# A change to a kernel

A Trainium2 kernel in raw Bass. Each change is traced through the code before it is run; then its result is given, and at the end why.

## The inputs

From the reference program:

~~~python
kernel_name = 'mk_xattn_ffn_d4_seqx_r8_1cff67'
~~~

The reference program's inputs, by name, type and shape:

~~~text
x: float32 [2, 256, 512]
ctx_4096: float32 [2, 512, 512]
mask_BxSxS2_ff0: float32 [2, 256, 512]
mask_SxS2_bk0: bool [256, 512]
L0_xattn_wq: float32 [512, 4096]
L0_xattn_wk: float32 [512, 1024]
L0_xattn_wv: float32 [512, 1024]
L0_xattn_wo: float32 [4096, 512]
L0_ffn_w12: float32 [1024, 512]
L0_ffn_b12: float32 [1024]
L0_ffn_w3: float32 [512, 512]
L0_ffn_b3: float32 [512]
L1_xattn_Wq: float32 [1536, 512]
L1_xattn_Wk: float32 [384, 512]
L1_xattn_Wv: float32 [384, 512]
L1_xattn_Wo: float32 [512, 1536]
L1_ffn_W_base: float32 [512, 512]
L1_ffn_b_base: float32 [512]
L1_ffn_W_router: float32 [8, 512]
L1_ffn_b_router: float32 [8]
L1_ffn_lora_A: float32 [8, 512, 16]
L1_ffn_lora_B: float32 [8, 16, 512]
L2_xattn_Wq: float32 [512, 4096]
L2_xattn_Wk: float32 [512, 512]
L2_xattn_Wv: float32 [512, 512]
L2_xattn_Wo: float32 [4096, 512]
L2_ffn_A: float32 [64, 16, 512]
L2_ffn_B: float32 [64, 512, 16]
L2_ffn_Wr: float32 [64, 512]
L3_xattn_w_q: float32 [512, 512]
L3_xattn_w_k: float32 [128, 512]
L3_xattn_w_v: float32 [128, 512]
L3_xattn_w_out: float32 [512, 512]
L3_ffn_W1: float32 [2048, 512]
L3_ffn_b1: float32 [2048]
L3_ffn_W2: float32 [512, 2048]
L3_ffn_b2: float32 [512]
~~~

## The kernel

This version passes the check below. Parts that the changes do not touch are left out, as marked.

~~~python
from contextlib import ExitStack
import numpy as np
import concourse.bass as bass
from concourse import mybir
ALU = mybir.AluOpType
ACT = mybir.ActivationFunctionType
AX = mybir.AxisListType
F32 = mybir.dt.float32
F32R = mybir.dt.float32r
BF16 = mybir.dt.bfloat16
U8 = mybir.dt.uint8
P = 128
B, SQ, SK, D = 2, 256, 512, 512
T = B * SQ
C = B * SK
DK = D // P
TT = T // P
HG = 4
NEG = -3.0e38
F32_MAX = 3.4028234663852886e38
MAGIC = 12582912.0
FFN_H = 2048
KB = 1024
class Layer:
    def __init__(self, name, groups, hd, self_keys, kv_every, rope):
        self.name, self.groups, self.hd, self.kv_every, self.rope = name, groups, hd, kv_every, rope
        self.self_keys = self_keys
        self.keys = SK + (SQ if self_keys else 0)
        self.kt = self.keys // P
        self.parts = 3 if self_keys else 2
        self.early = 2
        self.kv_tiles = 3 * self.parts
        self.kv_hi = 2 * self.parts
        self.pieces = [(0, 4), (4, 2)] if self_keys else [(0, 4)]
        self.scale = float(hd) ** -0.5
# ... lines 36 to 38 left out
TILES = 2 * B * HG
UNITS = B * HG
PIPE = TILES + 4
# ... lines 42 to 44 left out
def program(nc, A, out):
    ctx = ExitStack()
    with ctx:
# ... lines 48 to 50 left out
        def at(name, shape, dt, kb):
            return nc.alloc_sbuf_tensor_at(name, shape, dt, offset=base + int(kb * KB))
        def sem(name):
            return ctx.enter_context(nc.semaphore(name))
# ... lines 55 to 58 left out
        W = {"q": [at("wq_hi", [P, 4, 512], F32R, 64), at("wq_lo", [P, 4, 512], F32R, 72)],
# ... lines 60 to 63 left out
        RAW = {"q": raw_big, "o": raw_big, "kv": raw_kv}
# ... lines 65 to 71 left out
        nmax = at("nmax", [P, TILES], F32, 116.8125)
        rsum = at("rsum", [P, TILES], F32, 116.875)
        rinv = at("rinv", [P, TILES], F32, 116.9375)
# ... lines 75 to 83 left out
            def take(name, shape, dt):
                nonlocal o
                size = int(np.prod(shape[1:])) * 4
                a = at(f"{l.name}_{name}", shape, dt, o)
                o += size / KB
                return a
# ... lines 90 to 99 left out
        SP = {l.name: attention_space(l) for l in (L0, L1, L2)}
# ... lines 101 to 139 left out
        HT = FFN_H // P
# ... lines 141 to 170 left out
        ps_s = ctx.enter_context(nc.psum_tensor("ps_s", [P, 4, 512], F32))
        ps_t = [ctx.enter_context(nc.psum_tensor(f"ps_t{i}", [P, 512], F32)) for i in range(3)]
        ps_o = ctx.enter_context(nc.psum_tensor("ps_o", [P, 512], F32))
# ... lines 174 to 186 left out
        g_full = sem("gemm_tile_full")
        g_hi = sem("gemm_tile_hi_out")
        g_free = sem("gemm_tile_out")
        s_link = sem("dve_chain")
        s_plink = sem("pool_chain")
        s_ra = sem("rotated")
        s_S = sem("scores_ready")
        s_max = sem("max_ready")
        s_exp = sem("probs_ready")
        s_rec = sem("sum_inverse_ready")
        s_scl = [sem("even_probs_normalised"), sem("odd_probs_normalised")]
        s_T = sem("probs_turned")
        s_thi = sem("turned_hi_out")
        s_tlo = sem("turned_lo_out")
        s_pv = sem("attention_out_ready")
        s_ohi = sem("attention_out_hi")
        s_olo = sem("attention_out_lo")
        s_rot = sem("rotation_parts")
        s_swap = sem("halves_swapped")
        s_qk = sem("rotated_operand_ready")
        s_nat = [sem("even_rows_in"), sem("odd_rows_in")]
        s_out = sem("stored")
        class Start:
            def __init__(self, g, hi, tile, piece, unit, q, kv, o):
                self.g, self.hi, self.tile, self.piece, self.unit = g, hi, tile, piece, unit
                self.q, self.kv, self.o = q, kv, o
        counts = {n: 0 for n in ("g", "hi", "tile", "piece", "unit", "q", "kv", "o")}
        START = {}
        def phase(name, **adds):
            START[name] = Start(**counts)
            for k, v in adds.items():
                counts[k] += v
        def attention_counts(l):
            n = l.groups
            kv = n // l.kv_every
            parts = B * (2 if l.self_keys else 1)
            phase(l.name, g=8 * n + 2 * kv * parts, hi=4 * n + kv * parts, tile=n * TILES,
                  piece=n * TILES * len(l.pieces) + kv * parts, unit=n * UNITS, q=n, kv=kv, o=n)
# ... lines 225 to 240 left out
        def passes(pe, o, a, b, start, stop):
            pe.matmul(o, a[0], b[0], start=start, stop=False)
            pe.matmul(o, a[0], b[1], start=False, stop=False)
            return pe.matmul(o, a[1], b[0], start=False, stop=stop)
        def planes(t, *index):
            return [p[index] for p in t]
        def load(sp, role, n, src, before, parts=P, cols=512, tiles=4):
            if before is not None:
                sp.wait_ge(w_rdy[before[0]], before[1] * 8)
            sp.dma_start(RAW[role][0:parts, 0:tiles, 0:cols], src).then_inc(w_in[role], 16)
        def split(pool, role, n, used, piece, parts=P, cols=512):
            if piece == 0:
                pool.wait_ge(w_in[role], n * 16 + 16)
                if used is not None:
                    pool.wait_ge(g_full, used)
            w = RAW[role][0:parts, piece, 0:cols]
            hi = W[role][0][0:parts, piece, 0:cols]
            lo = W[role][1][0:parts, piece, 0:cols]
            pool.tensor_tensor(hi, w, one[0:parts, 0:1].to_broadcast([parts, cols]), ALU.mult).then_inc(w_rdy[role], 1)
            pool.wait_ge(w_rdy[role], n * 8 + (2 * piece + 1))
            pool.tensor_tensor(lo, w, hi.bitcast(F32), ALU.subtract).then_inc(w_rdy[role], 1)
        def split_all(pool, role, n, used, parts=P, cols=512):
            for piece in range(4):
                split(pool, role, n, used, piece, parts, cols)
        class Norm:
            def __init__(self, i):
                self.i, self.c = i, START[f"ln{i}"]
            def dve(self, e, link):
                if self.c.g:
                    e.wait_ge(g_free, self.c.g)
                for t in range(TT - 1 if self.c.g else 0, TT):
                    last = e.bn_stats(st[:, t, :], x[:, t, :])
                link(last)
                for t in range(TT):
                    last = e.bn_aggr(mv[:, t, :], st[:, t, :])
                link(last)
                e.tensor_scalar(veps[:, :], mv[:, :, 1], 1e-5, None, ALU.add).then_inc(s_ve, 1)
                e.wait_ge(s_rstd, self.i + 1)
                if self.i:
                    e.wait_ge(g_full, self.c.g)
                for t in range(TT):
                    e.tensor_scalar(xn[:, t, :], x[:, t, :], mv[:, t, 0:1], rstd[:, t:t + 1],
                                    ALU.subtract, ALU.mult).then_inc(s_xn, 1)
                turn_dve(e, self.c.g, self.c.hi, xT, turn_banks)
            def pool(self, e):
                e.wait_ge(s_ve, self.i + 1)
                e.tensor_tensor(rstd[:, :], veps[:, :], mhalf[:, :], ALU.pow).then_inc(s_rstd, 1)
            def pe(self, e):
                e.wait_ge(s_xn, TT * (self.i + 1))
                turn_pe(e, xn, self.c.g, turn_banks)
            def act(self, e):
                turn_act(e, self.c.g, self.c.hi, xT, turn_banks)
        def banks_at(g):
            return [ring[(g + d) % 4] for d in range(4)]
        def turn_pe(e, src, g, banks):
            for d in range(4):
                if g + d > 3:
                    e.wait_ge(g_free, g + d - 3)
                for t in range(TT):
                    mm = e.transpose(banks[d][:, t * P:(t + 1) * P], src[:, t, d * P:(d + 1) * P], ident[:, :])
                mm.then_inc(g_full, 1)
        def hi_act(e, dst, src, g, scale=1.0):
            e.wait_ge(g_full, g + 1)
            e.activation(dst, src, ACT.Copy, scale=scale).then_inc(g_hi, 1)
        def lo_dve(e, dst, hi, src, hin, scale=1.0):
            e.wait_ge(g_hi, hin + 1)
            if scale == 1.0:
                e.tensor_tensor(dst, src, hi.bitcast(F32), ALU.subtract).then_inc(g_free, 1)
                return
            e.scalar_tensor_tensor(out=dst, in0=src, scalar=scale, in1=hi.bitcast(F32),
                                   op0=ALU.mult, op1=ALU.subtract).then_inc(g_free, 1)
        def turn_act(e, g, hi, dst, banks):
            for d in range(4):
                hi_act(e, dst[0][:, d, :], banks[d][:, :], g + d)
        def turn_dve(e, g, hi, dst, banks):
            for d in range(4):
                lo_dve(e, dst[1][:, d, :], dst[0][:, d, :], banks[d][:, :], hi + d)
        class Job:
            def __init__(self, n, kind, g, i, own, end):
                self.n, self.kind, self.g, self.i, self.own, self.end = n, kind, g, i, own, end
                self.width = SQ if own else 512
                self.hi = self.rope = self.stage = None
        ORDER = {
            "l0": ["k1 o0 o1 v1 o2 o3 q0 k0 q1 v0 q2 q3"],
            "l1": ["k1 K1 o0 v1 V1 o1 o2 o3 q0 k0 K0 q1 v0 V0 q2 q3"],
            "l2": ["k1 K1 o0 v1 V1 o1 o2 o3 q0 q1 q2 q3", "o0 o1 o2 o3 q0 q1 k0 K0 q2 v0 V0 q3"],
        }
        FIRST = {"l0": "q0 q1 q2 q3 k0 v0", "l1": "q0 k0 K0 q1 v0 V0 q2 q3", "l2": "q0 k0 K0 q1 v0 V0 q2 q3"}
        class Attention:
            def __init__(self, l, A, first_before, free=None):
                self.free = free
                self.l, self.s, self.c = l, SP[l.name], START[l.name]
                self.wkv, self.wq, self.wo = A[l.name + "_wkv"], A[l.name + "_wq"], A[l.name + "_wo"]
                self.first_before = first_before
                self.kvs = l.groups // l.kv_every
                self.N = l.groups * TILES
                self.place()
            def place(self):
                l = self.l
                self.jobs, self.parts, self.ended, self.values = [], {}, {}, {}
                def job(name, g, slots):
                    kind, i = name[0].lower(), int(name[1])
                    j = Job(len(self.jobs), kind, g, i, name[0].isupper(), slots[-1])
                    self.jobs.append(j)
                    for part, k in enumerate(slots):
                        self.parts.setdefault(k, []).append((j, part))
                    self.ended.setdefault(j.end, []).append(j)
                    if kind == "v":
                        self.values.setdefault(j.end + 1, []).append(j)
                first = FIRST[l.name].split()
                self.begin = -len(first)
                for n, name in enumerate(first):
                    job(name, 0, [self.begin + n] * 4)
                for g in range(l.groups):
                    order = ORDER[l.name][g % l.kv_every].split()
                    per = len(order) * 4 // TILES
                    kv = g // l.kv_every
                    for n, name in enumerate(order):
                        own = {"q": g + 1, "o": g - 1}.get(name[0], kv + (name[1] == "0"))
                        last = l.groups if name[0] in "qo" else self.kvs
                        if 0 <= own < last:
                            job(name, own, [g * TILES + (4 * n + part) // per for part in range(4)])
                n = self.N
                job("o0", l.groups - 1, [n - 2, n - 2, n - 1, n - 1])
# ... lines 365 to 384 left out
                assert len(self.jobs) == 8 * l.groups + 2 * self.kvs * B * (2 if l.self_keys else 1)
            def full(self, j):
                return self.c.g + j.n + 1
            def bank(self, j):
                return (ring[3], ps_t[2][:, :])[j.n % 2]
            def unit_at(self, k):
                return (k - 5) // 2 if k % 2 and 0 <= k - 5 < self.N else None
            def turned(self, tile):
                return self.c.piece + self.piece[tile, len(self.l.pieces) - 1] + 1
            def scores_out(self, k):
                return ring[k % 2] if self.l.rope else \
                    ps_s[:, :, :].rearrange("p a n -> p (a n)")[:, 768 * (k % 2):768 * (k % 2) + 768]
            def key_at(self, k, kk):
                if k % 2 == 0 or not self.l.self_keys:
                    return kk * P
                return kk * P + SQ if kk < 4 else (kk - 4) * P
            def q_planes(self, g):
                return self.s.q[g % 2]
            def o_planes(self, u, hd):
                hh, b = u % HG, u // HG % B
                return [a[0:hd, hh, b * SQ:(b + 1) * SQ] for a in self.s.q[u // UNITS % 2]]
            def qk_tile(self, j, plane):
                hd, sp = self.l.hd, self.s
                if j.kind == "q":
                    return sp.q[j.g % 2][plane][0:hd, j.i, :]
                return sp.k[plane][0:hd, j.i, SK:SK + SQ] if j.own else sp.k[plane][0:hd, j.i, 0:SK]
            def v_tile(self, j, plane):
                lo, hi = (4, 6) if j.own else (0, 4)
                return self.s.v[plane][:, j.i, lo:hi, 0:self.l.hd]
            def v_turned(self, j):
                return ps_t[self.v_piece[j.n] % 2][:, 0:j.width].rearrange("p (t d) -> p t d", d=P)[:, :, 0:self.l.hd]
            def raw_before(self, g):
                return ("q", self.c.q + 1) if g == 0 else ("o", self.c.o + g)
            def sp_first(self, e):
                l, c = self.l, self.c
                load(e, "q", c.q, self.wq[0], self.first_before, cols=HG * l.hd)
                load(e, "kv", c.kv, self.wkv[0], ("kv", c.kv) if c.kv else None, cols=2 * l.hd)
            def sp(self, e):
                l, c = self.l, self.c
                for g in range(l.groups):
                    before = self.raw_before(g)
                    if g + 1 < l.groups:
                        load(e, "q", None, self.wq[g + 1], before, cols=HG * l.hd)
                        before = ("q", c.q + g + 2)
                    kv = g // l.kv_every
                    if g % l.kv_every == 0 and kv + 1 < self.kvs:
                        load(e, "kv", None, self.wkv[kv + 1], ("kv", c.kv + kv + 1), cols=2 * l.hd)
                    load(e, "o", None, self.wo[g], before, parts=l.hd)
            def pool_first(self, e):
                l, c = self.l, self.c
                split_all(e, "kv", c.kv, self.free["kv"], cols=2 * l.hd)
                for piece in range(2):
                    split(e, "q", c.q, self.free["q"], piece, cols=HG * l.hd)
            def pool_second(self, e):
                for piece in range(2, 4):
                    split(e, "q", self.c.q, None, piece, cols=HG * self.l.hd)
            def pool(self, e):
                l, c, sp = self.l, self.c, self.s
                def next_q(g, piece):
                    if g + 1 < l.groups:
                        split(e, "q", c.q + g + 1, self.full(self.find["q", g, 3, False]), piece, cols=HG * l.hd)
                def next_kv(g, piece):
                    kv = g // l.kv_every
                    if g % l.kv_every == 0 and kv + 1 < self.kvs:
                        split(e, "kv", c.kv + kv + 1, self.full(self.find["v", kv, 1, l.self_keys]), piece, cols=2 * l.hd)
                def own_o(g, piece):
                    used = self.full(self.find["o", g - 1, 3, False]) if g else c.g
                    split(e, "o", c.o + g, used, piece, parts=l.hd)
# ... lines 453 to 461 left out
                for k in self.slots:
                    for j in self.ended.get(k - 1, ()):
                        if j.rope is not None:
                            r = j.rope
                            e.wait_ge(g_free, self.full(j))
                            e.wait_ge(s_rot, r + 1)
                            e.tensor_tensor(sp.ra[:, r % 2, :], sp.ra[:, r % 2, :], sp.rb[:, r % 2, :], ALU.add)\
                                .then_inc(s_ra, 1)
                    g, s = k // TILES, k % TILES
                    if not 0 <= k < self.N:
# ... lines 472 to 484 left out
            def pe(self, e):
                l, c, sp = self.l, self.c, self.s
                hd = l.hd
                def operand_ready(j):
                    if j.rope is not None:
                        e.wait_ge(s_qk, j.rope + 1)
                    else:
                        e.wait_ge(g_free, self.full(j))
                def project(j, part):
                    o = self.bank(j)
# ... lines 495 to 523 left out
                def scores(k):
# ... lines 525 to 535 left out
                    if k >= 2:
                        e.wait_ge(s_max if l.rope else s_exp, c.tile + k - 1)
                    at = self.key_at(k, 0)
                    mm = passes(e, o[:, at:at + SK], q, planes(sp.k, slice(0, hd), b, slice(0, SK)), True, True)
                    if l.self_keys:
                        if k >= 1:
                            e.wait_ge(s_exp, c.tile + k)
                        at = self.key_at(k, 4)
                        mm = passes(e, o[:, at:at + SQ], q, planes(sp.k, slice(0, hd), b, slice(SK, SK + SQ)), True, True)
                    mm.then_inc(s_S, 1)
                def take_turn_bank(p):
                    if p >= 2:
                        e.wait_ge(s_tlo, c.piece + p - 1)
                    return ps_t[p % 2]
                def turn(k):
                    e.wait_ge(s_scl[k % 2], (c.tile + k) // 2 + 1)
                    for m, (k0, nk) in enumerate(l.pieces):
                        o = take_turn_bank(self.piece[k, m])
                        for kk in range(nk):
                            at = self.key_at(k, k0 + kk)
                            mm = e.transpose(o[:, kk * P:(kk + 1) * P], sp.p[:, k % 3, at:at + P], ident[:, :])
                        mm.then_inc(s_T, 1)
                def turn_values(j):
                    o = take_turn_bank(self.v_piece[j.n])
                    e.wait_ge(g_free, self.full(j))
                    for t in range(j.width // P):
                        mm = e.transpose(o[:, t * P:t * P + hd], xn[0:hd, j.stage % 4, t * P:(t + 1) * P], ident[0:hd, 0:hd])
                    mm.then_inc(s_T, 1)
                def attend(u):
                    b = u // HG % B
                    if u % UNITS % HG == 0 and u // UNITS % l.kv_every == 0:
                        for own in range(2 if l.self_keys else 1):
                            j = self.find["v", u // UNITS // l.kv_every, b, own == 1]
                            e.wait_ge(s_tlo, c.piece + self.v_piece[j.n] + 1)
                    e.wait_ge(s_tlo, self.turned(2 * u + 1))
                    if u >= 1:
                        e.wait_ge(s_olo, c.unit + u)
                    for kk in range(l.kt):
                        mm = passes(e, ps_o[0:hd, 0:SQ], planes(sp.v, slice(None), b, kk, slice(0, hd)),
                                    planes(sp.pt[u % 2], slice(None), kk, slice(None)), kk == 0, kk == l.kt - 1)
                    mm.then_inc(s_pv, 1)
                for k in self.slots:
                    if 0 <= k < self.N:
# ... lines 579 to 587 left out
            def act(self, e):
                l, c, sp = self.l, self.c, self.s
                hd = l.hd
                def turned_hi(k):
                    u, qt = k // 2, k % 2
                    if qt == 0 and u >= 2:
                        e.wait_ge(s_pv, c.unit + u - 1)
                    for m, (k0, nk) in enumerate(l.pieces):
                        p = self.piece[k, m]
                        e.wait_ge(s_T, c.piece + p + 1)
                        e.activation(sp.pt[u % 2][0][:, k0:k0 + nk, qt * P:(qt + 1) * P],
                                     ps_t[p % 2][:, 0:nk * P].rearrange("p (k q) -> p k q", q=P), ACT.Copy).then_inc(s_thi, 1)
                for k in self.slots:
                    if 0 <= k - 3 < self.N:
                        turned_hi(k - 3)
                    if 0 <= k - 1 < self.N and k % 2:
                        e.wait_ge(s_rec, c.tile + k)
                        pr = sp.p[:, (k - 1) % 3, :]
                        e.activation(pr, pr, ACT.Copy, scale=rinv[:, (k - 1) % TILES:(k - 1) % TILES + 1]).then_inc(s_scl[0], 1)
                    for j in self.values.get(k, ()):
                        e.wait_ge(s_T, c.piece + self.v_piece[j.n] + 1)
                        e.activation(self.v_tile(j, 0), self.v_turned(j), ACT.Copy).then_inc(s_thi, 1)
                    if 0 <= k < self.N:
                        i = k % TILES
                        e.wait_ge(s_max, c.tile + k + 1)
                        e.activation(sp.p[:, k % 3, :], sp.p[:, k % 3, :] if l.rope else self.scores_out(k), ACT.Exp,
                                     bias=nmax[:, i:i + 1], scale=-1.0 if l.rope else 1.0,
                                     accum_out=rsum[:, i:i + 1]).then_inc(s_exp, 1)
                    u = self.unit_at(k)
                    if u is not None:
                        e.wait_ge(s_pv, c.unit + u + 1)
                        e.activation(self.o_planes(u, hd)[0], ps_o[0:hd, 0:SQ], ACT.Copy).then_inc(s_ohi, 1)
                    for j in self.ended.get(k - 1, ()):
                        if j.rope is not None:
                            e.wait_ge(s_ra, j.rope + 1)
                            e.activation(self.qk_tile(j, 0), sp.ra[:, j.rope % 2, :], ACT.Copy,
                                         scale=l.scale if j.kind == "q" else 1.0).then_inc(g_hi, 1)
                    for j in self.ended.get(k, ()):
                        if j.rope is not None:
                            e.wait_ge(g_full, self.full(j))
                            if j.rope >= 2:
                                e.wait_ge(s_ra, j.rope - 1)
                            for p0, p1 in ((0, 64), (64, 0)):
                                e.activation(sp.rb[p0:p0 + 64, j.rope % 2, :], self.bank(j)[p1:p1 + 64, :], ACT.Copy)\
                                    .then_inc(s_swap, 1)
                        elif j.kind in "qk":
                            e.wait_ge(g_full, self.full(j))
                            e.activation(self.qk_tile(j, 0), self.bank(j)[0:hd, 0:j.width], ACT.Copy,
                                         scale=l.scale if j.kind == "q" else 1.0).then_inc(g_hi, 1)
            def dve(self, e, link):
                l, c, sp = self.l, self.c, self.s
                hd = l.hd
                def largest(k):
                    g, i = k // TILES, k % TILES
                    b, qt = i // (2 * HG), i % 2
                    e.wait_ge(s_S, c.tile + k + 1)
                    if l.rope:
                        if k >= 3:
                            e.wait_ge(s_T, self.turned(k - 3))
                        e.tensor_tensor_reduce(out=sp.p[:, k % 3, :], in0=self.scores_out(k), in1=sp.mask[:, 2 * b + qt, :],
                                               scale=-1.0, scalar=F32_MAX, op0=ALU.add, op1=ALU.min,
                                               accum_out=nmax[:, i:i + 1]).then_inc(s_max, 1)
                    else:
                        e.tensor_reduce(nmax[:, i:i + 1], self.scores_out(k), AX.X, ALU.max, negate=True).then_inc(s_max, 1)
                def turned_lo(k):
                    u, qt = k // 2, k % 2
                    for m, (k0, nk) in enumerate(l.pieces):
                        p = self.piece[k, m]
                        pt = [a[:, k0:k0 + nk, qt * P:(qt + 1) * P] for a in sp.pt[u % 2]]
                        e.wait_ge(s_thi, c.piece + p + 1)
                        e.tensor_tensor(pt[1], ps_t[p % 2][:, 0:nk * P].rearrange("p (k q) -> p k q", q=P),
                                        pt[0].bitcast(F32), ALU.subtract).then_inc(s_tlo, 1)
                def operand_lo(j, src, done):
                    dst, hi = self.qk_tile(j, 1), self.qk_tile(j, 0)
                    e.wait_ge(g_hi, c.hi + j.hi + 1)
                    if j.kind == "k":
                        e.tensor_tensor(dst, src, hi.bitcast(F32), ALU.subtract).then_inc(done, 1)
                    else:
                        e.scalar_tensor_tensor(out=dst, in0=src, scalar=l.scale, in1=hi.bitcast(F32),
                                               op0=ALU.mult, op1=ALU.subtract).then_inc(done, 1)
                def rotate(j):
                    b2 = B if j.kind == "q" else 1
                    def v3(a):
                        return a.rearrange("p (b t) -> p b t", b=b2)
                    def tab(t):
                        a = t[:, 0:512 // b2]
                        return a.rearrange("p (b t) -> p b t", b=1) if b2 == 1 else a.unsqueeze(1).to_broadcast([P, b2, SQ])
                    ra_, rb_ = v3(sp.ra[:, j.rope % 2, :]), v3(sp.rb[:, j.rope % 2, :])
                    e.wait_ge(s_swap, 2 * j.rope + 2)
                    e.tensor_tensor(rb_, rb_, tab(sp.sin), ALU.mult).then_inc(s_rot, 1)
                    e.wait_ge(g_full, self.full(j))
                    if j.rope >= 2:
                        e.wait_ge(s_qk, j.rope - 1)
                    e.tensor_tensor(ra_, v3(self.bank(j)), tab(sp.cos), ALU.mult).then_inc(g_free, 1)
                def project_out(j):
                    e.wait_ge(g_full, self.full(j))
                    if j.kind == "v":
                        if j.stage >= 4:
                            old = [v for v in self.jobs if v.stage == j.stage - 4][0]
                            e.wait_ge(s_T, c.piece + self.v_piece[old.n] + 1)
                        e.tensor_copy(xn[0:hd, j.stage % 4, 0:j.width], self.bank(j)[0:hd, 0:j.width]).then_inc(g_free, 1)
                        return
                    t = j.i
                    if j.g:
                        e.wait_ge(g_free, self.full(self.find["o", j.g - 1, t, False]))
                    e.tensor_tensor(x[:, t, :], self.bank(j), x[:, t, :], ALU.add).then_inc(g_free, 1)
                    if j.g == l.groups - 1 and t < TT - 1:
                        e.wait_ge(g_free, self.full(j))
                        e.bn_stats(st[:, t, :], x[:, t, :])
                for k in self.slots:
                    for j in self.ended.get(k - 2, ()):
                        if j.rope is not None:
                            operand_lo(j, sp.ra[:, j.rope % 2, :], s_qk)
                    for j in self.ended.get(k - 1, ()):
                        if j.rope is not None:
                            rotate(j)
                    if 0 <= k - 1 < self.N:
                        i = (k - 1) % TILES
                        e.wait_ge(s_exp, c.tile + k)
                        e.reciprocal(rinv[:, i:i + 1], rsum[:, i:i + 1]).then_inc(s_rec, 1)
                        if k % 2 == 0:
                            e.wait_ge(s_rec, c.tile + k)
                            pr = sp.p[:, (k - 1) % 3, :]
                            e.tensor_scalar(pr, pr, rinv[:, i:i + 1], None, ALU.mult).then_inc(s_scl[1], 1)
                    if 0 <= k - 3 < self.N:
                        turned_lo(k - 3)
                    if 0 <= k < self.N:
                        largest(k)
                    for j in self.values.get(k, ()):
                        e.wait_ge(s_thi, c.piece + self.v_piece[j.n] + 1)
                        e.tensor_tensor(self.v_tile(j, 1), self.v_turned(j), self.v_tile(j, 0).bitcast(F32),
                                        ALU.subtract).then_inc(s_tlo, 1)
                    u = self.unit_at(k)
                    if u is not None:
                        e.wait_ge(s_ohi, c.unit + u + 1)
                        ot = self.o_planes(u, hd)
                        e.tensor_tensor(ot[1], ps_o[0:hd, 0:SQ], ot[0].bitcast(F32), ALU.subtract).then_inc(s_olo, 1)
                    for j in self.ended.get(k, ()):
                        if j.rope is not None:
                            continue
                        if j.kind in "qk":
                            operand_lo(j, self.bank(j)[0:hd, 0:j.width], g_free)
                        else:
                            project_out(j)
        def ring_of(n, c):
            return ring[(c.g + n) % 4]
        def turned(e, c, d, n=0):
            if n == 0:
                e.wait_ge(g_free, c.g - 3 + d)
        def take_bank(e, n, c):
            if c.g + n > 3:
                e.wait_ge(g_free, c.g + n - 3)
            return ring_of(n, c)
        def token_gemm(e, n, c, a, b, kts, width=512):
            for t in range(TT):
                o = take_bank(e, n + t, c)
                for k in kts:
                    if c is c1:
                        turned(e, c, k, n + t)
                    mm = passes(e, o[:, 0:width], a(k, t), b(k), k == kts[0], k == kts[-1])
                mm.then_inc(g_full, 1)
        def add_to_x(e, n, c, last=False):
            for t in range(TT):
                e.wait_ge(g_full, c.g + n + t + 1)
                e.tensor_tensor(x[:, t, :], ring_of(n + t, c), x[:, t, :], ALU.add).then_inc(g_free, 1)
                if last and t < TT - 1:
                    e.wait_ge(g_free, c.g + n + t + 1)
                    e.bn_stats(st[:, t, :], x[:, t, :])
        def add_row(e, row, link):
            for t in range(TT):
                last = e.tensor_tensor(x[:, t, :], x[:, t, :], row, ALU.add)
            link(last)
        def xT_of(d, t):
            return planes(xT, slice(None), d, slice(t * P, (t + 1) * P))
        c0 = START["f0"]
        s_f0e, s_f0s, s_f0hi, s_f0lo = (sem(f"f0_{n}") for n in ("exp", "bias_negated", "hi", "lo"))
        def f0_sp(e):
            load(e, "q", c0.q, A["f0_w12"][0], ("o", c0.o))
            e.wait_ge(g_full, c0.g - 4)
            e.dma_start(f0_b12[:, :], A["f0_b12"]).then_inc(s_lay, 16)
            e.dma_start(f_rowb[:, :], A["f0_b3"]).then_inc(s_lay, 16)
            load(e, "o", c0.o, A["f0_w12"][1], ("q", c0.q + 1))
            e.wait_ge(g_full, c0.g)
            load(e, "f", 0, A["f0_w3"], None)
        def f0_pool_first(e):
            split_all(e, "q", c0.q, c0.g - 8)
        def f0_pool(e):
            split_all(e, "o", c0.o, c0.g - 4)
            split_all(e, "f", 0, c0.g - 4)
# ... lines 777 to 791 left out
        def f0_act(e):
            for j in range(4):
                e.wait_ge(g_full, c0.g + 2 * j + 1)
                e.wait_ge(s_f0s, 1)
                if j >= 2:
                    e.wait_ge(g_free, c0.g + 2 * j - 3)
                e.activation(f0_e[:, j % 2, :], ring_of(2 * j, c0), ACT.Exp, bias=f0_nb[:, j:j + 1],
                             scale=-1.0).then_inc(s_f0e, 1)
                e.wait_ge(g_free, c0.g + 2 * j + 2)
                e.activation(f_h[0][:, j, :], f0_g[:, :], ACT.Copy).then_inc(s_f0hi, 1)
        def f0_dve(e, link):
            e.wait_ge(s_lay, LAY["f0"])
            e.tensor_scalar(f0_nb[:, :], f0_b12[:, :], -1.0, None, ALU.mult).then_inc(s_f0s, 1)
            for j in range(4):
                e.wait_ge(s_f0e, j + 1)
                link(e.tensor_scalar(f0_s[:, :], f0_e[:, j % 2, :], 1.0, None, ALU.add))
                link(e.reciprocal(f0_e[:, j % 2, :], f0_s[:, :]))
                e.scalar_tensor_tensor(out=f0_s[:, :], in0=ring_of(2 * j, c0), scalar=f0_b12[:, j:j + 1],
                                       in1=f0_e[:, j % 2, :], op0=ALU.add, op1=ALU.mult).then_inc(g_free, 1)
                e.wait_ge(g_full, c0.g + 2 * j + 2)
                e.wait_ge(g_free, c0.g + 2 * j + 1)
                e.scalar_tensor_tensor(out=f0_g[:, :], in0=ring_of(2 * j + 1, c0), scalar=f0_b12[:, 4 + j:5 + j],
                                       in1=f0_s[:, :], op0=ALU.add, op1=ALU.mult).then_inc(g_free, 1)
                e.wait_ge(s_f0hi, j + 1)
                e.tensor_tensor(f_h[1][:, j, :], f0_g[:, :], f_h[0][:, j, :].bitcast(F32),
# ... lines 817 to 820 left out
        def f1_sp(e):
            load(e, "kv", c1.kv, A["f1_wa"], ("kv", c1.kv), cols=256)
            load(e, "q", c1.q, A["f1_wb"], ("o", c1.o))
            e.wait_ge(g_full, c1.g - 4)
            e.dma_start(f_rowb[:, :], A["f1_bb"]).then_inc(s_lay, 16)
            e.dma_start(f1_br[:, :], A["f1_br"]).then_inc(s_lay, 16)
            load(e, "o", c1.o, A["f1_lb"], ("q", c1.q + 1), cols=128)
        def f1_pool_first(e):
            split_all(e, "kv", c1.kv, c1.g - 8, cols=256)
            split_all(e, "q", c1.q, c1.g - 8)
        def f1_pool(e):
            split_all(e, "o", c1.o, c1.g - 4, cols=128)
# ... lines 833 to 850 left out
        def f1_act(e):
            hi_act(e, f1_ht[0][:, :], ring_of(8, c1), c1.g + 8)
        def f1_dve(e, link):
# ... lines 854 to 871 left out
            for t in range(TT):
                hv = f1_h[:, t, :].rearrange("p (e r) -> p e r", e=8)
                e.tensor_tensor(hv, hv, f1_w[:, t, :].unsqueeze(2).to_broadcast([P, 8, 16]), ALU.mult).then_inc(s_f1h, 1)
            add_row(e, f_rowb[:, :], link)
            add_to_x(e, 4, c1)
# ... lines 877 to 881 left out
        def f2_sp(e):
            load(e, "kv", c2.kv, A["f2_wr"], ("kv", c2.kv), cols=64)
            load(e, "q", c2.q, A["f2_wa"][0], ("o", c2.o))
            load(e, "o", c2.o, A["f2_wa"][1], ("q", c2.q + 1))
            load(e, "q", c2.q + 1, A["f2_wb"][1], ("o", c2.o + 1))
            e.wait_ge(g_full, c2.g)
            load(e, "f", 1, A["f2_wb"][0], ("f", 1))
        def f2_pool_first(e):
            split_all(e, "kv", c2.kv, c2.g - 8, cols=64)
            split_all(e, "q", c2.q, c2.g - 8)
        def f2_pool(e):
            split_all(e, "o", c2.o, c2.g - 4)
            split_all(e, "f", 1, c2.g - 4)
            split_all(e, "q", c2.q + 1, c2.g + 5)
# ... lines 896 to 918 left out
        def f2_act(e):
            for t in range(TT):
                e.wait_ge(s_f2m, 1)
                e.activation(f2_g[:, t, :], f2_s[:, t, :], ACT.Exp, bias=f2_nm[:, t:t + 1]).then_inc(s_f2e, 1)
            for half in range(2):
                turn_act(e, c2.g + 9 + 4 * half, c2.hi + 4 * half, f2_h[half], banks_at(c2.g + 9 + 4 * half))
        def f2_dve(e, link):
# ... lines 926 to 930 left out
            for src, k, dst in ((f2_s, 0, f2_a), (f2_a, 1, f2_b)):
# ... lines 932 to 936 left out
                link(last)
            e.tensor_scalar(f2_nm[:, :], f2_m[:, :, 0, 0], -1.0, None, ALU.mult).then_inc(s_f2m, 1)
            link(e.tensor_tensor(f2_a[:, :, :], f2_b[:, :, :], f2_s[:, :, :], ALU.not_equal))
            e.wait_ge(s_f2e, TT)
# ... lines 941 to 946 left out
            for half in range(2):
                for t in range(TT):
                    n = 1 + 4 * half + t
                    e.wait_ge(g_full, c2.g + n + 1)
                    e.tensor_tensor(f2_tok[:, half, t, :].rearrange("p (k r) -> p k r", r=16),
                                    ring_of(n, c2).rearrange("p (k r) -> p k r", r=16),
                                    f2_g[:, t, 32 * half:32 * half + 32].unsqueeze(2).to_broadcast([P, 32, 16]),
                                    ALU.mult).then_inc(g_free, 1)
            for half in range(2):
                turn_dve(e, c2.g + 9 + 4 * half, c2.hi + 4 * half, f2_h[half], banks_at(c2.g + 9 + 4 * half))
# ... lines 957 to 960 left out
        def l3_sp(e):
            load(e, "kv", c3.kv, A["l3_wkv"][0], ("kv", c3.kv), cols=192)
            load(e, "q", c3.q, A["l3_wq"][0], ("q", c3.q))
            e.wait_ge(g_full, c3.g - 4)
            e.dma_start(l3m8[:, :, :], A["l3_mask"]).then_inc(s_lay, 16)
            e.dma_start(l3sel[:, :], A["l3_sel"]).then_inc(s_lay, 16)
            load(e, "kv", c3.kv + 1, A["l3_wkv"][1], ("kv", c3.kv + 1), cols=192)
            load(e, "o", c3.o, A["l3_wo"][0], ("q", c3.q + 1))
            load(e, "q", c3.q + 1, A["l3_wq"][1], ("o", c3.o + 1))
            load(e, "o", c3.o + 1, A["l3_wo"][1], ("q", c3.q + 2))
        def l3_pool_first(e):
            for g in range(4):
                if g == 2:
                    split_all(e, "kv", c3.kv, c2.g + 1, cols=192)
                    e.wait_ge(g_full, c3.g - 4)
                for y in range(2):
                    e.memset(l3y[g][y][:, :].bitcast(F32), 0.0).then_inc(s3["zero"], 1)
        def l3_pool(e):
# ... lines 979 to 981 left out
            for G in range(2):
                if G == 1:
                    split_all(e, "o", c3.o + 1, c3.g + L3_G)
                for i in range(L3_TILES):
                    e.wait_ge(s3["rec"], G * L3_TILES + i + 1)
                    e.tensor_tensor(l3p[:, i % 4, :], l3p[:, i % 4, :], rinv[:, i % TILES:i % TILES + 1].to_broadcast([P, SK]),
                                    ALU.mult).then_inc(s3["scl"], 1)
                    if i % 16 == 8:
                        split(e, "q", c3.q + 1 + G, c3.g + L3_G * G + 10, i // 16)
        def l3_tile(i):
            return i // 16, i // 4 % 4, i // 2 % 2, i % 2
        def l3_out(u):
            return ring[1][:, 0:SQ] if u % 2 else ps_o[:, 0:SQ]
        def l3_pe(e):
            for G in range(2):
# ... lines 997 to 1024 left out
                for i in range(L3_PIPE):
                    if i < L3_TILES:
                        m, g, b, qt = l3_tile(i)
                        if i >= 2:
                            e.wait_ge(s3["max"], k0 + i - 1)
                        for y in range(2):
                            mm = e.matmul(ring[i % 2 * 2], l3x[:, m, b * SQ + qt * P:b * SQ + (qt + 1) * P],
# ... lines 1032 to 1056 left out
        def l3_ot(u, y):
            m, g, b, _ = l3_tile(2 * u)
            return l3ot[y][32 * g:32 * g + 32, m, b * SQ:(b + 1) * SQ]
# ... lines 1060 to 1165 left out
            def rows_in(cc):
                if cc >= 2:
                    e.wait_ge(s4["rows_int"], cc - 1)
                e.dma_start(q_nat[cc % 2][:, :], A["f3_w1n"][cc] if cc < 4 else A["f3_w2n"][cc - 4]).then_inc(s_nat[cc % 2], 16)
            def load_chunk(cc):
                role = "qo"[cc % 2]
                src = A["f3_w1"][cc] if cc < 4 else A["f3_w2"][cc - 4]
                before = ("o", cf.o + cc // 2) if role == "q" else ("q", cf.q + cc // 2 + 1)
                load(e, role, (cf.q if role == "q" else cf.o) + cc // 2, src, before)
# ... lines 1175 to 1196 left out
        def f3_pool(e):
            for cc in range(1, 8):
                if 2 <= cc < 6:
                    e.wait_ge(s4["out_full"], 4 * (cc - 1))
                if cc >= 6:
                    e.wait_ge(s4["used"], 4 * (cc - 5))
                split_all(e, "qo"[cc % 2], (cf.q, cf.o)[cc % 2] + cc // 2, cf.g - 4)
# ... lines 1204 to 1220 left out
            def turn_largest(which):
                if which == 0:
                    e.wait_ge(s4["largest"], 1)
                else:
                    e.wait_ge(s4["magnitude_used"], HT)
                for t in range(TT):
                    mm = e.transpose(scale_bank[0][:, t * P:(t + 1) * P], q_amx[:, t * P:(t + 1) * P], ident[:, :])
                mm.then_inc(s4["row_full"], 1)
            def spread(which):
                e.wait_ge(s4["diag"], which + 1)
                if which == 2:
                    e.wait_ge(s4["row_out"], 3)
                for t in range(TT):
                    mm = e.matmul(scale_bank[1][:, t * P:(t + 1) * P], ones[:, :], diag4[:, t, :], start=True, stop=True)
                mm.then_inc(s4["row_full"], 1)
# ... lines 1236 to 1309 left out
            def outlier_hi(hb):
                if hb >= 8:
                    e.wait_ge(s4["used"], hb - 7)
                e.activation(ho[0][:, hb % 8, :], h[:, hb, :], ACT.Copy, scale=q_mo[:, hb:hb + 1]).then_inc(s4["hi"], 1)
# ... lines 1314 to 1324 left out
            def masks(n):
                e.tensor_scalar(q_mo[:, 0:n], q_cm[:, 0:n], 3.0, None, ALU.is_gt)
                return e.tensor_scalar(q_mi[:, 0:n], q_cm[:, 0:n], 3.0, None, ALU.is_le)
# ... lines 1328 to 1344 left out
            def make_diag(scales):
                for t in range(4):
                    last = e.tensor_scalar(diag4[:, t, :], ident[:, :], scales[:, t:t + 1], None, ALU.mult)
                last.then_inc(s4["diag"], 1)
            def token_scales(before):
                e.wait_ge(s4["row_full"], before + 1)
                e.tensor_reduce(q_tm[:, :], scale_bank[0].rearrange("p (t n) -> p t n", t=TT), AX.X, ALU.max)\
                    .then_inc(s4["row_out"], 1)
                e.wait_ge(s4["row_out"], before + 1)
                link(e.tensor_scalar(q_ts[:, :], q_tm[:, :], 1.0 / 127.0, 1e-8, ALU.mult, ALU.max))
                make_diag(q_ts)
            def scale_rows(before):
                e.wait_ge(s4["row_full"], before + 1)
                e.tensor_copy(q_srow[:, :], scale_bank[1]).then_inc(s4["row_out"], 1)
                e.wait_ge(s4["row_out"], before + 1)
                link(e.reciprocal(q_rrow[:, :], q_srow[:, :]))
            def quantise(dst, src, keep, i, done):
                t = q_t[:, i % 2, :]
                link(e.scalar_tensor_tensor(out=t, in0=src, scalar=keep, in1=q_rrow[:, :], op0=ALU.mult, op1=ALU.mult))
                link(e.tensor_scalar(t, t, MAGIC, MAGIC + 127.0, ALU.add, ALU.min))
                e.tensor_scalar(dst, t, MAGIC - 127.0, -MAGIC, ALU.max, ALU.add).then_inc(done, 1)
# ... lines 1366 to 1403 left out
            def outlier_lo(hb):
                e.wait_ge(s4["hi"], hb + 1)
                e.scalar_tensor_tensor(out=ho[1][:, hb % 8, :], in0=h[:, hb, :], scalar=q_mo[:, hb:hb + 1],
                                       in1=ho[0][:, hb % 8, :].bitcast(F32), op0=ALU.mult, op1=ALU.subtract)\
                    .then_inc(s4["lo"], 1)
# ... lines 1409 to 1442 left out
        LAY = {"l0": 16 * 3, "f0": 16 * 5, "f1": 16 * 7, "l3": 16 * 9, "f3": 16 * 11}
# ... lines 1444 to 1541 left out
            def link(ins):
                links[0] += 1
                ins.then_inc(s_link, 1)
                e.wait_ge(s_link, links[0])
# ... lines 1546 to 1565 left out
    def k_tiles(w):
        return w.reshape(-1, 128, w.shape[1]).transpose(1, 0, 2)
    def groups(w, n):
        return np.stack([k_tiles(w[:, j * (w.shape[1] // n):(j + 1) * (w.shape[1] // n)]) for j in range(n)])
    def head_rows(w, n, hd):
        return w.reshape(n, 4, hd, 512).transpose(0, 2, 1, 3)
    def rows(b):
        return np.broadcast_to(b, (128, b.shape[0]))
# ... lines 1574 to 1621 left out
def kernel(**inputs):
# ... lines 1623 to 1629 left out
    A = {k[3:]: nc.dram_tensor(k, v.shape, _mybir.dt.from_np(v.dtype), kind="ExternalInput").ap() for k, v in arrays.items()}
    out = nc.dram_tensor("out", (2, 256, 512), _mybir.dt.float32, kind="ExternalOutput").ap()
# ... lines 1632 to 1635 left out
~~~

## The check

Each version is built for the chip and then run in the instruction-level simulator with its race detector on. The run must end, and the outputs must be finite and agree with the reference within bounds. A version can fail by a data race, a semaphore race, a deadlock, NaN or inf, wrong values, a read of memory that it has not written, or a refusal by the build. The simulator fills memory that was never written with NaN and refuses most reads of bytes that still belong to an earlier tile. The race detector takes semaphore waits and drains, with what follows from them, as order. Queue order serves between TensorE's matmuls and transposes, except in the row-tile case below; on another engine it does not order a compute instruction's write after an earlier compute instruction's read, whatever the distance. It also counts as data races, when nothing orders them, two engines on one PSUM bank and 32-partition quadrant, reads included; two matmuls from different row tiles of one tiling mode into one bank and quadrant; and two Pool instructions in which different Q7 cores both read or both write the same 16 partitions, the cores being counted from each operand's start partition. A wait on an engine's compute instruction covers its earlier compute instructions. Most reads of SBUF or PSUM bytes last written under another tensor's name are refused, padding included.

## Change 1, to the kernel above

~~~diff
--- before.py
+++ after.py
@@ -325,7 +325,7 @@
             "l1": ["k1 K1 o0 v1 V1 o1 o2 o3 q0 k0 K0 q1 v0 V0 q2 q3"],
             "l2": ["k1 K1 o0 v1 V1 o1 o2 o3 q0 q1 q2 q3", "o0 o1 o2 o3 q0 q1 k0 K0 q2 v0 V0 q3"],
         }
-        FIRST = {"l0": "q0 q1 q2 q3 k0 v0", "l1": "q0 k0 K0 q1 v0 V0 q2 q3", "l2": "q0 k0 K0 q1 v0 V0 q2 q3"}
+        FIRST = {"l0": "k0 v0 q0 q1 q2 q3", "l1": "q0 k0 K0 q1 v0 V0 q2 q3", "l2": "q0 k0 K0 q1 v0 V0 q2 q3"}
         class Attention:
             def __init__(self, l, A, first_before, free=None):
                 self.free = free
@@ -346,7 +346,7 @@
                         self.parts.setdefault(k, []).append((j, part))
                     self.ended.setdefault(j.end, []).append(j)
                     if kind == "v":
-                        self.values.setdefault(j.end + 1, []).append(j)
+                        self.values.setdefault((j.end + 2) | 1, []).append(j)
                 first = FIRST[l.name].split()
                 self.begin = -len(first)
                 for n, name in enumerate(first):
@@ -600,29 +600,7 @@
                 for k in self.slots:
                     if 0 <= k - 3 < self.N:
                         turned_hi(k - 3)
-                    if 0 <= k - 1 < self.N and k % 2:
-                        e.wait_ge(s_rec, c.tile + k)
-                        pr = sp.p[:, (k - 1) % 3, :]
-                        e.activation(pr, pr, ACT.Copy, scale=rinv[:, (k - 1) % TILES:(k - 1) % TILES + 1]).then_inc(s_scl[0], 1)
-                    for j in self.values.get(k, ()):
-                        e.wait_ge(s_T, c.piece + self.v_piece[j.n] + 1)
-                        e.activation(self.v_tile(j, 0), self.v_turned(j), ACT.Copy).then_inc(s_thi, 1)
-                    if 0 <= k < self.N:
-                        i = k % TILES
-                        e.wait_ge(s_max, c.tile + k + 1)
-                        e.activation(sp.p[:, k % 3, :], sp.p[:, k % 3, :] if l.rope else self.scores_out(k), ACT.Exp,
-                                     bias=nmax[:, i:i + 1], scale=-1.0 if l.rope else 1.0,
-                                     accum_out=rsum[:, i:i + 1]).then_inc(s_exp, 1)
-                    u = self.unit_at(k)
-                    if u is not None:
-                        e.wait_ge(s_pv, c.unit + u + 1)
-                        e.activation(self.o_planes(u, hd)[0], ps_o[0:hd, 0:SQ], ACT.Copy).then_inc(s_ohi, 1)
                     for j in self.ended.get(k - 1, ()):
-                        if j.rope is not None:
-                            e.wait_ge(s_ra, j.rope + 1)
-                            e.activation(self.qk_tile(j, 0), sp.ra[:, j.rope % 2, :], ACT.Copy,
-                                         scale=l.scale if j.kind == "q" else 1.0).then_inc(g_hi, 1)
-                    for j in self.ended.get(k, ()):
                         if j.rope is not None:
                             e.wait_ge(g_full, self.full(j))
                             if j.rope >= 2:
@@ -630,10 +608,33 @@
                             for p0, p1 in ((0, 64), (64, 0)):
                                 e.activation(sp.rb[p0:p0 + 64, j.rope % 2, :], self.bank(j)[p1:p1 + 64, :], ACT.Copy)\
                                     .then_inc(s_swap, 1)
-                        elif j.kind in "qk":
+                    if 0 <= k - 1 < self.N and k % 2:
+                        e.wait_ge(s_rec, c.tile + k)
+                        pr = sp.p[:, (k - 1) % 3, :]
+                        e.activation(pr, pr, ACT.Copy, scale=rinv[:, (k - 1) % TILES:(k - 1) % TILES + 1]).then_inc(s_scl[0], 1)
+                    for j in self.ended.get(k - 1, ()):
+                        if j.rope is None and j.kind in "qk":
                             e.wait_ge(g_full, self.full(j))
                             e.activation(self.qk_tile(j, 0), self.bank(j)[0:hd, 0:j.width], ACT.Copy,
                                          scale=l.scale if j.kind == "q" else 1.0).then_inc(g_hi, 1)
+                    if 0 <= k < self.N:
+                        i = k % TILES
+                        e.wait_ge(s_max, c.tile + k + 1)
+                        e.activation(sp.p[:, k % 3, :], sp.p[:, k % 3, :] if l.rope else self.scores_out(k), ACT.Exp,
+                                     bias=nmax[:, i:i + 1], scale=-1.0 if l.rope else 1.0,
+                                     accum_out=rsum[:, i:i + 1]).then_inc(s_exp, 1)
+                    for j in self.values.get(k, ()):
+                        e.wait_ge(s_T, c.piece + self.v_piece[j.n] + 1)
+                        e.activation(self.v_tile(j, 0), self.v_turned(j), ACT.Copy).then_inc(s_thi, 1)
+                    for j in self.ended.get(k - 2, ()):
+                        if j.rope is not None:
+                            e.wait_ge(s_ra, j.rope + 1)
+                            e.activation(self.qk_tile(j, 0), sp.ra[:, j.rope % 2, :], ACT.Copy,
+                                         scale=l.scale if j.kind == "q" else 1.0).then_inc(g_hi, 1)
+                    u = self.unit_at(k)
+                    if u is not None:
+                        e.wait_ge(s_pv, c.unit + u + 1)
+                        e.activation(self.o_planes(u, hd)[0], ps_o[0:hd, 0:SQ], ACT.Copy).then_inc(s_ohi, 1)
             def dve(self, e, link):
                 l, c, sp = self.l, self.c, self.s
                 hd = l.hd
@@ -673,12 +674,11 @@
                         a = t[:, 0:512 // b2]
                         return a.rearrange("p (b t) -> p b t", b=1) if b2 == 1 else a.unsqueeze(1).to_broadcast([P, b2, SQ])
                     ra_, rb_ = v3(sp.ra[:, j.rope % 2, :]), v3(sp.rb[:, j.rope % 2, :])
-                    e.wait_ge(s_swap, 2 * j.rope + 2)
-                    e.tensor_tensor(rb_, rb_, tab(sp.sin), ALU.mult).then_inc(s_rot, 1)
-                    e.wait_ge(g_full, self.full(j))
                     if j.rope >= 2:
                         e.wait_ge(s_qk, j.rope - 1)
+                    e.wait_ge(s_swap, 2 * j.rope + 2)
                     e.tensor_tensor(ra_, v3(self.bank(j)), tab(sp.cos), ALU.mult).then_inc(g_free, 1)
+                    e.tensor_tensor(rb_, rb_, tab(sp.sin), ALU.mult).then_inc(s_rot, 1)
                 def project_out(j):
                     e.wait_ge(g_full, self.full(j))
                     if j.kind == "v":
@@ -695,12 +695,6 @@
                         e.wait_ge(g_free, self.full(j))
                         e.bn_stats(st[:, t, :], x[:, t, :])
                 for k in self.slots:
-                    for j in self.ended.get(k - 2, ()):
-                        if j.rope is not None:
-                            operand_lo(j, sp.ra[:, j.rope % 2, :], s_qk)
-                    for j in self.ended.get(k - 1, ()):
-                        if j.rope is not None:
-                            rotate(j)
                     if 0 <= k - 1 < self.N:
                         i = (k - 1) % TILES
                         e.wait_ge(s_exp, c.tile + k)
@@ -709,10 +703,23 @@
                             e.wait_ge(s_rec, c.tile + k)
                             pr = sp.p[:, (k - 1) % 3, :]
                             e.tensor_scalar(pr, pr, rinv[:, i:i + 1], None, ALU.mult).then_inc(s_scl[1], 1)
+                    if 0 <= k < self.N:
+                        largest(k)
+                    for j in self.ended.get(k - 1, ()):
+                        if j.rope is not None:
+                            rotate(j)
                     if 0 <= k - 3 < self.N:
                         turned_lo(k - 3)
-                    if 0 <= k < self.N:
-                        largest(k)
+                    for j in self.ended.get(k - 1, ()):
+                        if j.rope is not None:
+                            continue
+                        if j.kind in "qk":
+                            operand_lo(j, self.bank(j)[0:hd, 0:j.width], g_free)
+                        else:
+                            project_out(j)
+                    for j in self.ended.get(k - 3, ()):
+                        if j.rope is not None:
+                            operand_lo(j, sp.ra[:, j.rope % 2, :], s_qk)
                     for j in self.values.get(k, ()):
                         e.wait_ge(s_thi, c.piece + self.v_piece[j.n] + 1)
                         e.tensor_tensor(self.v_tile(j, 1), self.v_turned(j), self.v_tile(j, 0).bitcast(F32),
@@ -722,13 +729,6 @@
                         e.wait_ge(s_ohi, c.unit + u + 1)
                         ot = self.o_planes(u, hd)
                         e.tensor_tensor(ot[1], ps_o[0:hd, 0:SQ], ot[0].bitcast(F32), ALU.subtract).then_inc(s_olo, 1)
-                    for j in self.ended.get(k, ()):
-                        if j.rope is not None:
-                            continue
-                        if j.kind in "qk":
-                            operand_lo(j, self.bank(j)[0:hd, 0:j.width], g_free)
-                        else:
-                            project_out(j)
         def ring_of(n, c):
             return ring[(c.g + n) % 4]
         def turned(e, c, d, n=0):
~~~

### Trace

1. Hunks in diff order.
- `FIRST["l0"]` becomes `k0 v0 q0 q1 q2 q3`.
- `values` slots become `(j.end + 2) | 1`.
- In `act`, the swap copies into `sp.rb` and the plain q/k hi copies (banks `ring[3]`, `ps_t[2]`) move to `ended.get(k - 1)` or stay one slot later. The rotated hi copy moves from `k - 1` to `k - 2`, and the exp and value copies are reordered.
- In `rotate`, `g_full` is dropped, the `s_qk` wait goes first, and the `ra_` product comes before the `rb_` product.
- In `dve`, `operand_lo` for rotated jobs moves from `k - 2` (first in the slot) to `k - 3` (late in the slot). `rotate` moves after `largest`. Plain jobs move from `k` to `k - 1`.

2. Values slots. For l0, `v0` ends at -5, so (-3)|1 = -3, and its copy to `xn` is at slot -4. In l1, `v0` ends at -4 and `V0` at -3, so both land on slot -1, with staging copies at -3 and -2. In the l1 loop, `v1` ends at 3 and goes to 5, while `V1` ends at 4 and goes to 7. Staging precedes turning in each case. The PE placement is left out.

3. Does dropping `g_full` in `rotate` leave the bank read unordered? ACT runs `e.wait_ge(g_full, self.full(j))` before both swap copies, and DVE then waits `s_swap` at `2 * j.rope + 2`. That wait covers the matmul and ACT's reads of the bank, so the order holds.

4. Does moving `s_rot` after `g_free` hurt Pool? Pool waits both `g_free` at `self.full(j)` and `s_rot` at `r + 1` before adding `ra` and `rb`. Both products are still covered.

5. Which layer rotates? `tab` uses 512 columns for keys with `b2 = 1`, and `v3(self.bank(j))` spans all 512. A 256-wide own-key job would not match that. `scores_out` for rope is one 512-wide bank, so it has no room for 768 keys. l1 and l2 carry `K` jobs; l0 does not. The rotating layer is therefore l0.

6. Slots for l0's opening jobs. `self.begin = -len(first)` = -6, and each job takes `[self.begin + n] * 4`. The ends are k0 -6, v0 -5, q0 -4, q1 -3, q2 -2, q3 -1. Where `rope` is assigned is left out (`place`). Its use as a running count (`s_qk` at `j.rope + 1`, `s_swap` at `2 * j.rope + 2`, parity buffers) requires order among rotated jobs. `v` takes the `stage` path in `project_out`. So k0=0, q0=1, q1=2, q2=3, q3=4.

7. `ra` has two slots, guarded by `if j.rope >= 2: e.wait_ge(s_qk, j.rope - 1)`. The only increments of `s_qk` come from `operand_lo(j, sp.ra[...], s_qk)` on DVE itself. Can DVE reach the wait before its own increment? By slot:
- Slot -5: `rotate(k0)`, no `s_qk` wait.
- Slot -3: `rotate(q0)`, no wait; then `operand_lo(k0)` (k - 3 = -6), giving `s_qk` = 1.
- Slot -2: `rotate(q1)` waits `s_qk` ≥ 1, which is met. k - 3 = -5 is v0, which is not rotated.
- Slot -1: `rotate(q2)` (k - 1 = -2) waits `s_qk` ≥ 2. The second increment is `operand_lo(q0)` (k - 3 = -4), in the same slot but written after the `rotate` loop.

8. Could another instruction give the missing increment? ACT's rotated hi copy increments `g_hi` and Pool increments `s_ra`; neither touches `s_qk`. DVE's stream is in order and its wait sits in front of the incrementing instruction. `s_qk` stays at 1 and DVE stops for ever.

9. Did the old order have this? Before, `operand_lo` ran at `k - 2`, ahead of `rotate` at `k - 1`. For rotated jobs in consecutive slots ending at e-2 and e, lo came at slot e and rotate at e+1, so the wait was met. The new placement puts both in slot e+1 with rotate first. The extra v0 between k0 and q0 spares only q1.

10. Remaining places. Plain jobs now need one further slot after their end, so the last `o3` depends on where `self.slots` ends. That line is left out, so nothing is decided from it. The q/k bank release one slot later also meets PE lines that are left out.

11. Weighing. The self-wait in step 7 involves one engine, does not depend on timing, and falls in the first attention layer's prologue before any tile of scores. No earlier unordered access was found: steps 3 and 4 close those. The forecast is a hang on DVE at `rotate(q2)` in l0.

Verdict before the run: it deadlocks (chance of passing: 4 in 100).

### Result

The version deadlocked.

~~~text
DeadlockException: Deadlock detected!
simulate(): machine quiescent with 12 timeline(s) still parked — deadlock:
  Core 0: DVE waits for an instruction of its own.
  Core 0: DVE is stuck at I-21315 (EventSemaphore, just before kernel.py:680): rotated_operand_ready (Sem137) is 1 and must be >= 2. DVE I-21319 (TensorScalarPtr, kernel.py:667) would add 1, but comes 3 instructions after this wait, on the same engine; 46 more instructions would add to it.
  Core 0: PE is stuck at I-2101 (EventSemaphore, just before kernel.py:242): rotated_operand_ready (Sem137) is 1 and must be >= 2. DVE I-21319 (TensorScalarPtr, kernel.py:667) would add 1, but comes 3 instructions after I-21315, where DVE is stuck; 46 more instructions would add to it.
  Core 0: ACT is stuck at I-17239 (Activation, kernel.py:623): max_ready (Sem124) is 0 and must be >= 1. DVE I-27385 (ISA, kernel.py:648) would add 1, but comes 5 instructions after I-21315, where DVE is stuck; 319 more instructions
~~~

## Trying a fix

Step 7 found this fault: `Sem137`, `rotated_operand_ready`, is 1 and DVE needs 2 at `I-21315`; its own `I-21319` comes 3 instructions later. The `ended.get(k - 3)` loop must precede the `rotate` loop. Dropping the wait would let `ra` be overwritten while still needed.

~~~diff
--- before.py
+++ after.py
@@ -706,4 +706,7 @@
                     if 0 <= k < self.N:
                         largest(k)
+                    for j in self.ended.get(k - 3, ()):
+                        if j.rope is not None:
+                            operand_lo(j, sp.ra[:, j.rope % 2, :], s_qk)
                     for j in self.ended.get(k - 1, ()):
                         if j.rope is not None:
@@ -718,7 +721,4 @@
                         else:
                             project_out(j)
-                    for j in self.ended.get(k - 3, ()):
-                        if j.rope is not None:
-                            operand_lo(j, sp.ra[:, j.rope % 2, :], s_qk)
                     for j in self.values.get(k, ()):
                         e.wait_ge(s_thi, c.piece + self.v_piece[j.n] + 1)
~~~

At slot -1 `operand_lo(q0)` now precedes `rotate(q2)`; one slot later q1 precedes q3. Its `g_hi` comes from ACT's previous slot, so no new cycle shows there. Loop jobs in `l0` end at distinct slots, which keeps the rule. No memory is added. The risk lies in left-out lines: the last `o3` against `self.slots`, and PE's order of scores, turns and projections, now that banks are released after `largest(k)`. Chance of passing: 77 in 100.

The patched version passed the check.

The run confirms that the order of the two loops was the fault and that the later slots hold, with the end of `self.slots` and PE's left-out order, which the forecast had left open; the patched version was not run on a chip. The patch cures the fault. It gives up only the late place of `operand_lo` within its slot; the `k - 3` slot stays. No other printed place needs mending.

## Why change 1 failed

The deciding rule comes from the code: a wait on an engine's own increment is met only if that increment stands earlier in the engine's program. The `k - 3` loop has to precede `rotate`. Before the change, `operand_lo` at `k - 2`, ahead of `rotate` at `k - 1`, protected these lines.

The Trainium skill's PSUM page calls the VectorE queue strict FIFO, so a chip would hang too (not run).

The trace in hindsight. The forecast before the first run was right, and steps 7 and 8 decided it. Step 6 inferred the rope numbering from use, because `place` is partly left out; the required value 2 agrees with q2=3. Step 10 left open the end of `self.slots` and the later bank release; the patched version leaves both as they stood in change 1 and passes, so the check settles them, though not for a chip. The `rotate` reordering weighed in steps 3 and 4 also stands in the patched version.

To carry over. When a software-pipelined stage is delayed by a slot, compare its new place in the engine's program with every wait on that same engine that its increment feeds, using the actual job order, prologue included, and the buffer distance (two here).
